# A change to a kernel

A Trainium2 kernel in raw Bass. Each change is traced through the code before it is run; then its result is given, and at the end why.

## The inputs

The reference program's inputs, by name, type and shape:

~~~text
x: float32 [4, 256, 128]
ctx_1024: float32 [4, 1601, 128]
L0_attn_Wq: float32 [128, 128]
L0_attn_Wk: float32 [128, 128]
L0_attn_Wv: float32 [128, 128]
L0_attn_Wb: float32 [4, 128]
L0_attn_conv_q: float32 [128, 4]
L0_attn_conv_k: float32 [128, 4]
L0_attn_conv_v: float32 [128, 4]
L0_attn_fir_s: float32 [4, 32, 3]
L0_attn_fir_m: float32 [4, 32, 15]
L0_attn_fir_l: float32 [4, 32, 63]
L0_attn_gate_w: float32 [4, 5, 128]
L0_attn_gate_b: float32 [4, 5]
L0_attn_log_temp: float32 [4, 1]
L0_attn_eps_param: float32 [4, 1]
L0_attn_norm_w: float32 [32]
L0_attn_Wo: float32 [128, 128]
L0_xattn_w_cq: float32 [128]
L0_xattn_b_cq: float32 []
L0_xattn_w_c: float32 [128]
L0_xattn_b_c: float32 []
L0_xattn_w_q: float32 [128]
L0_xattn_b_q: float32 []
L0_xattn_W_l: float32 [128, 512]
L0_xattn_b_l: float32 [128]
L0_ffn_gamma: float32 [128]
L0_ffn_beta: float32 [128]
L0_ffn_Wg: float32 [8, 128]
L0_ffn_bg: float32 [8]
L0_ffn_W1: float32 [8, 512, 128]
L0_ffn_b1: float32 [8, 512]
L0_ffn_W2: float32 [8, 128, 512]
L0_ffn_b2: float32 [8, 128]
L1_attn_w_qkv: float32 [128, 384]
L1_attn_b_qkv: float32 [384]
L1_attn_w_out: float32 [128, 128]
L1_attn_b_out: float32 [128]
L1_xattn_g_norm: float32 [128]
L1_xattn_null_kv: float32 [2, 64]
L1_xattn_Wq: float32 [128, 1024]
L1_xattn_Wkv: float32 [128, 2048]
L1_xattn_q_scale: float32 [64]
L1_xattn_k_scale: float32 [64]
L1_xattn_Wout: float32 [1024, 128]
L1_xattn_g_out: float32 [128]
L1_ffn_gate_w: float32 [128, 24]
L1_ffn_gate_b: float32 [24]
L1_ffn_w1: float32 [24, 128, 512]
L1_ffn_b1: float32 [24, 512]
L1_ffn_w2: float32 [24, 512, 128]
L1_ffn_b2: float32 [24, 128]
L2_attn_W_disp: float32 [128, 256]
L2_attn_W_val: float32 [128, 128]
L2_attn_rel_pos_emb: float32 [64, 16]
L2_attn_W_strain: float32 [16, 16]
L2_attn_W_pos: float32 [16, 16]
L2_attn_W_bond: float32 [16, 1]
L2_attn_W_dmg: float32 [16, 16]
L2_attn_b_dmg: float32 [16]
L2_attn_W_dmg_out: float32 [16, 1]
L2_attn_b_dmg_out: float32 [1]
L2_attn_W_cproj: float32 [128, 128]
L2_xattn_Wq: float32 [128, 128]
L2_xattn_bq: float32 [128]
L2_xattn_Wk: float32 [128, 128]
L2_xattn_bk: float32 [128]
L2_xattn_Wv: float32 [128, 128]
L2_xattn_bv: float32 [128]
L2_xattn_Wo: float32 [128, 128]
L2_xattn_bo: float32 [128]
L2_ffn_Wqkv: float32 [6, 128, 3072]
L2_ffn_q_scale: float32 [6, 64]
L2_ffn_k_scale: float32 [6, 64]
L2_ffn_Wo: float32 [6, 1024, 128]
L2_ffn_ln_g: float32 [6, 128]
L2_ffn_ln_b: float32 [6, 128]
L2_ffn_W1: float32 [6, 128, 682]
L2_ffn_b1: float32 [6, 682]
L2_ffn_W2: float32 [6, 341, 128]
L2_ffn_b2: float32 [6, 128]
L3_attn_Wr: float32 [128, 128]
L3_attn_Wk: float32 [128, 128]
L3_attn_Wv: float32 [128, 128]
L3_attn_Ww: float32 [128, 128]
L3_attn_Wo: float32 [128, 128]
L3_xattn_Wq1: float32 [16, 128, 8]
L3_xattn_bq1: float32 [16, 8]
L3_xattn_Wk1: float32 [16, 128, 8]
L3_xattn_bk1: float32 [16, 8]
L3_xattn_Wv1: float32 [16, 128, 8]
L3_xattn_bv1: float32 [16, 8]
L3_xattn_Wo1: float32 [128, 128]
L3_xattn_bo1: float32 [128]
L3_xattn_Wq2: float32 [16, 128, 8]
L3_xattn_bq2: float32 [16, 8]
L3_xattn_Wk2: float32 [16, 128, 8]
L3_xattn_bk2: float32 [16, 8]
L3_xattn_Wv2: float32 [16, 128, 8]
L3_xattn_bv2: float32 [16, 8]
L3_xattn_Wo2: float32 [128, 128]
L3_xattn_bo2: float32 [128]
L3_ffn_w_up: float32 [512, 128]
L3_ffn_w_down: float32 [128, 512]
~~~

## The kernel

This version passes the check below. Parts that the changes do not touch are left out, as marked.

~~~python
from contextlib import ExitStack
import numpy as np
import concourse.bass as bass
from concourse import mybir
F32 = mybir.dt.float32
U32 = mybir.dt.uint32
ALU = mybir.AluOpType
ACT = mybir.ActivationFunctionType
AX = mybir.AxisListType
P = 128
B = 4
T = 256
D = 128
NT = B * T // P
TB = T // P
S = 1601
BANK = 512
class Counter:
    def __init__(self, place, name, per=1, ahead=0):
        self.sem = place.semaphore(name)
        self.per, self.ahead = per, ahead
    def nth(self, n, it=0):
        return it * self.per + (n + self.ahead)
# ... lines 24 to 34 left out
    def sbuf(self, name, shape, dt=F32):
        return self.ctx.enter_context(self.nc.sbuf_tensor(f"{self.name}_{name}", shape, dt))
# ... lines 37 to 41 left out
    def counter(self, name, per=1, ahead=0):
        return Counter(self, name, per, ahead)
class Model:
    def __init__(self, nc, ctx, dram):
        place = Place(nc, ctx, "model")
        self.nc, self.dram, self.place = nc, dram, place
# ... lines 48 to 57 left out
    def sbuf(self, name, shape, dt=F32):
        return self.ctx.enter_context(self.m.nc.sbuf_tensor(f"{self.name}_{name}", shape, dt))
    def counter(self, name):
        return self.m.place.counter(f"{self.name}_{name}")
# ... lines 62 to 66 left out
        place = Place(nc, ctx, "load")
# ... lines 68 to 91 left out
def post_norm(m, early, last=False):
# ... lines 93 to 95 left out
    with ExitStack() as ctx:
        place = Place(nc, ctx, "norm")
# ... lines 98 to 100 left out
        shift = place.sbuf("shift", [P, NT])
# ... lines 102 to 180 left out
        place = Place(nc, ctx, "rows")
# ... lines 182 to 227 left out
CH = T // 32
# ... lines 229 to 251 left out
FIRS = ((0, 3), (1, 15), (5, 63))
FIR_SETS = 21
def delta_project(m, early, kT, kqT, vbT, gates, total):
    nc = m.nc
    H = 4
    Q, K, V, BETA = 0, 1, 2, 3
    with ExitStack() as ctx:
        place = Place(nc, ctx, "proj")
# ... lines 260 to 310 left out
        at = {V: ps[0][:, 0:2, :], K: ps[0][:, 2:4, :], Q: ps[1][:, 0:2, :], BETA: ps[1][:, 2:4, :]}
# ... lines 312 to 334 left out
        def _(pe):
# ... lines 336 to 355 left out
            def filtered(f, half, sets):
                first, taps = FIRS[f]
# ... lines 358 to 396 left out
        def _(act):
            act.activation(xpad[:, :, 3:], by_batch(m.XT[:, :]), ACT.Copy).then_inc(padded.sem, 1)
# ... lines 399 to 525 left out
def delta_inverse(m, kT, kqT, vbT, u, k, wT, attnT):
    nc = m.nc
    H = 4
    LEVELS = 5
    with ExitStack() as ctx:
        place = Place(nc, ctx, "tiles")
# ... lines 532 to 539 left out
        vb = place.sbuf("vb", [P, CH, P])
# ... lines 541 to 623 left out
        def _(act):
            for i, (to, v) in enumerate(((k, ps[0][:, 0:2, :]), (kb, ps[1][:, 0:2, :]), (vb, ps[1][:, 2:4, :]))):
                act.wait_ge(turned.sem, turned.nth(i + 1))
                act.activation(to[:, :, :].rearrange("p c x -> p (c x)"), v.rearrange("p k x -> p (k x)"), ACT.Copy).then_inc(rows_taken.sem, 1)
            for g in range(2):
                act.wait_ge(grams_made.sem, grams_made.nth(g + 1))
                act.activation(by32(raw, g), out_of(g, 0, P), ACT.Copy).then_inc(raw_ready.sem, 1)
            for s in range(1, LEVELS):
                for g in range(2):
                    act.wait_ge(M_made.sem, M_made.nth(2 * (s - 1) + g + 1))
                    act.activation(inv[:, 4 * g:4 * g + 4, :], ps[g][:, :, 2 * P:3 * P], ACT.Copy)
                    act.activation(by32(M1, g), out_of(g, 0, P), ACT.Copy).then_inc(M_ready.sem, 1)
# ... lines 636 to 664 left out
def delta_scan(m, kqT, k, u, wT, attnT, gates, total):
    nc = m.nc
    H = 4
    with ExitStack() as ctx:
        place = Place(nc, ctx, "scan")
# ... lines 670 to 746 left out
        def _(act):
            act.wait_ge(o_made.sem, o_made.nth(CH))
            act.activation(delta[:, :, :].rearrange("p (t c) d -> p c t d", c=4),
                           ps_w[:, :, 32:32 + 2 * P].rearrange("p c (t d) -> p c t d", d=P), ACT.Copy).then_inc(o_taken.sem, 1)
# ... lines 751 to 762 left out
        def _(dve):
# ... lines 764 to 776 left out
            later = delta[:, 1:, :].rearrange("p c (h d) -> p c h d", d=32)
# ... lines 778 to 797 left out
NORM_RANGE = float(2 ** 20)
# ... lines 799 to 805 left out
    for to, source in loads:
# ... lines 807 to 810 left out
def context_attention(m, early, QT, OT, neg_max, scale=1.0, choose=0, w=None, cols=None, out_bias=None, wq=None):
# ... lines 812 to 836 left out
    with ExitStack() as ctx:
        place = Place(nc, ctx, "context")
        keys, w_in, first_in = early.keys, early.w_in, early.first_in
        rows = place.sbuf("rows", [P, 2, KC, D + 1])
        KT = place.sbuf("KT", [P, 2, S]) if choose else keys
        probs = place.sbuf("probs", [P, 2, S])
        rest = place.sbuf("rest", [P, 2, S]) if choose else None
# ... lines 844 to 958 left out
        def _(act):
            act.wait_ge(w_in.sem, w_in.nth(16 * early.small))
            for e in plan:
# ... lines 962 to 965 left out
                elif kind == "k":
                    c0, c1 = PIECES[i]
                    act.activation(KT[:, n % 2, c0:c1], full(act, e)[:, 0:c1 - c0], ACT.Identity, bias=cols[:, 1:2]).then_inc(taken.sem, 1)
# ... lines 969 to 971 left out
                elif kind == "t":
                    slot = full(act, e)
                    lo, hi = GROUPS[i]
                    if hi < KC:
                        act.activation(PT[:, n % 2, lo:hi, :].rearrange("p c x -> p (c x)"), slot, ACT.Copy).then_inc(taken.sem, 1)
                    else:
                        act.activation(PT[0:LAST, n % 2, lo, :], slot[0:LAST, 0:P], ACT.Copy).then_inc(taken.sem, 1)
                elif kind == "v":
                    act.wait_ge(inv_ready.sem, inv_ready.nth(n + 1))
                    act.activation(O[:, n % 2, :], ps_o[:, 0:D], ACT.Copy, scale=inv[:, n:n + 1]).then_inc(o_taken.sem, 1)
                elif kind == "ot":
                    act.wait_ge(ot_made.sem, ot_made.nth(n + 1))
                    act.activation(OT[:, n * P:(n + 1) * P], ps_t[:, 0:P], ACT.Copy).then_inc(ot_taken.sem, 1)
# ... lines 985 to 987 left out
        def _(pool):
            pool.memset(rows[:, :, :, D:D + 1], 1.0).then_inc(ones_ready.sem, 1)
            if choose:
                for n in range(NT):
# ... lines 992 to 995 left out
                    pool.tensor_tensor(probs[:, n % 2, :], probs[:, n % 2, :], rest[:, n % 2, :], ALU.mult).then_inc(masked.sem, 1)
# ... lines 997 to 1040 left out
def bidaf(m, early):
    nc = m.nc
    with ExitStack() as outer:
# ... lines 1044 to 1049 left out
        with ExitStack() as ctx:
# ... lines 1051 to 1103 left out
            def _(act):
# ... lines 1105 to 1107 left out
                act.activation(m.Y[:, :, :], ps_y[:, :, :].rearrange("p h (t d) -> p (h t) d", d=D), ACT.Copy).then_inc(first_taken.sem, 1)
# ... lines 1109 to 1159 left out
    early.before = early.sbuf("before", [P, P])
    early.below = early.sbuf("below", [P, E, E])
    early.own = early.sbuf("own", [P, 1])
# ... lines 1163 to 1181 left out
def moe(m, early, name, E, normed):
    nc = m.nc
    F = 512
    FC = F // P
    HALVES = B * T // BANK
    PAIRS = 2 * B * T
# ... lines 1188 to 1195 left out
    with ExitStack() as ctx:
        place = Place(nc, ctx, "moe")
# ... lines 1198 to 1203 left out
        number, before, below, own, spare, home = early.number, early.before, early.below, early.own, early.spare, early.home
# ... lines 1205 to 1208 left out
        at = place.sbuf("at", [P, NT, 8], U32)
        atf = place.sbuf("atf", [P, NT, 8])
        gate = place.sbuf("gate", [P, NT, 2])
        first = place.sbuf("first", [P, NT, E])
# ... lines 1213 to 1215 left out
        slot = place.sbuf("slot", [P, NT, 2])
# ... lines 1217 to 1326 left out
        def _(dve):
# ... lines 1328 to 1375 left out
            dve.tensor_tensor(both[:, :, :], first[:, :, :], second[:, :, :], ALU.add).then_inc(both_ready.sem, 1)
# ... lines 1377 to 1414 left out
            dve.tensor_scalar(chosen[:, :], expert[:, :], own[:, 0:1], None, ALU.is_equal).then_inc(chosen_ready.sem, 1)
# ... lines 1416 to 1436 left out
            dve.tensor_tensor(first[:, :, :], first[:, :, :], second[:, :, :], ALU.add).then_inc(gates_ready.sem, 1)
# ... lines 1438 to 1491 left out
        def _(pe):
# ... lines 1493 to 1531 left out
            def up(t):
# ... lines 1533 to 1540 left out
            def down(t):
# ... lines 1542 to 1570 left out
def early_narrow(m, early, a):
    H, G, K = 4, 4, a.keys
# ... lines 1573 to 1576 left out
    early.wo = early.sbuf("wo", [P, D])
# ... lines 1578 to 1598 left out
def narrow_attention(m, early, a, qsrc, result=None, following=None):
    nc = m.nc
    H, DH, G = 4, 8, 4
    K = a.keys
# ... lines 1603 to 1609 left out
    if a.context:
        pieces = [(0, 512), (512, 1024), (1024, 1536)]
        rest = (1536, K)
# ... lines 1613 to 1629 left out
    def context_events():
# ... lines 1631 to 1639 left out
        def put(at, key, *e):
            later = [p for p in places if p >= at]
# ... lines 1642 to 1692 left out
    with ExitStack() as ctx:
        place = Place(nc, ctx, "narrow")
        qk, cols, wv, wo, rows = early.qk, early.cols, early.wv, early.wo, early.rows
# ... lines 1696 to 1765 left out
        def _(sp):
# ... lines 1767 to 1769 left out
            if following is not None:
# ... lines 1771 to 1773 left out
                for h in range(H):
                    for k in range(2):
                        sp.dma_start(following.KQ[32 * h + DH:32 * h + DH + 1, k, :, 0:S], m.dram["c_ones"]).then_inc(following.ones_in.sem, 16)
            if a.context:
                for b in range(B):
# ... lines 1779 to 1782 left out
                    for g in range(G):
                        for h in range(H):
                            at = DH * (H * g + h)
                            sp.dma_start(KQ[32 * h:32 * h + DH, b % 2, g, :], close[at:at + DH, :]).then_inc(KQ_in[b % 2].sem, 16)
# ... lines 1787 to 1914 left out
        def _(act):
# ... lines 1916 to 1918 left out
            for e in plan:
# ... lines 1920 to 1948 left out
                elif kind == "take":
# ... lines 1950 to 1952 left out
                    act.activation(OTx[:, :], ps_o[:, 0:T], ACT.Copy).then_inc(pv_taken.sem, 1)
# ... lines 1954 to 2043 left out
    early.wo = early.sbuf("wo", [P, 8, D])
    early.null = early.sbuf("null", [P, 2, 256])
    early.gains = early.sbuf("gains", [P, 2])
# ... lines 2047 to 2062 left out
        place = Place(nc, ctx, "cosine")
# ... lines 2064 to 2067 left out
def wide_attention(m, early, xnT):
    nc = m.nc
    K = S + 1
# ... lines 2071 to 2132 left out
    with ExitStack() as ctx:
        place = Place(nc, ctx, "wide")
        wq, wk, wv, wo = early.wq, early.wk, early.wv, early.wo
        null, gains, source = early.null, early.gains, early.source
# ... lines 2137 to 2162 left out
        taken_act = place.counter("taken_act")
# ... lines 2164 to 2173 left out
        def wait_taken(engine, e):
            engine.wait_ge(taken_by(e).sem, taken_by(e).nth(side_rank[e]))
        def wait_made(engine, e):
            i = rank[e] % RING
            engine.wait_ge(made[i].sem, made[i].nth(rank[e] // RING + 1))
# ... lines 2179 to 2209 left out
        def _(pe):
            pe.wait_ge(cleared.sem, cleared.nth(2))
            pe.wait_ge(w_in.sem, w_in.nth(16 * 6))
            for e in plan:
                kind, n, i = e
                if kind in ("s1", "s2"):
                    s, pair, tile = n // 4, n % 4 // 2, n % 2
                    if n % 4 == 0 and kind == "s1":
                        wait_taken(pe, ("kt", s, KU - 1))
                        wait_taken(pe, ("qt", s, 0))
# ... lines 2220 to 2301 left out
        def _(act):
            act.preload_act_table_set("natural_log_exp_and_others")
            act.wait_ge(cleared.sem, cleared.nth(2))
            for e in plan:
                kind, n, i = e
                if kind in ("k", "q"):
# ... lines 2308 to 2310 left out
                    act.activation(raw[0:rows, u, 0:wide], bank[0:rows, 0:wide], ACT.Copy).then_inc(taken.sem, 1)
                elif kind == "v" and not by_dve(e):
# ... lines 2313 to 2316 left out
                    act.activation(V[0:rows, n % 2, 2 * i:2 * i + many, :], bank[0:rows, 0:wide].rearrange("p (c v) -> p c v", v=256), ACT.Copy)\
                       .then_inc(taken.sem, 1)
                elif kind == "kt":
# ... lines 2320 to 2322 left out
                    act.activation(KQ[:, n % 2, :, 2 * i * P:2 * i * P + wide],
                                   bank[:, 0:2 * many * P].rearrange("p (a c) -> p a c", a=2)[:, :, 0:wide], ACT.Copy).then_inc(taken.sem, 1)
                elif kind == "root":
# ... lines 2326 to 2344 left out
                elif kind == "turn" and not by_dve(e):
                    to, src, taken = take_turn(act, e)
                    act.activation(to, src, ACT.Copy).then_inc(taken.sem, 1)
                elif kind == "take":
# ... lines 2349 to 2351 left out
                    act.activation(OT[:, n // 4 % 2, n % 4, :], bank[:, 0:P], ACT.Copy).then_inc(taken.sem, 1)
# ... lines 2353 to 2382 left out
        def _(dve):
            dve.wait_ge(w_in.sem, w_in.nth(16 * 6))
            dve.tensor_scalar(gains[:, 0:1], gains[:, 0:1], gains[:, 1:2], 8.0 * NORM_RANGE, ALU.mult, ALU.mult)
            dve.drain().then_inc(cleared.sem, 1)
            dve.wait_ge(cleared.sem, cleared.nth(2))
            for e in plan:
                kind, n, i = e
                if kind == "sum":
# ... lines 2391 to 2398 left out
                elif kind == "root":
# ... lines 2400 to 2408 left out
                elif kind == "qt":
                    bank, taken = full(dve, e)
                    dve.tensor_scalar(KQ[:, n % 2, :, K:], bank[:, :].rearrange("p (a c) -> p a c", a=2), gains[:, 0:1], None, ALU.mult)\
# ... lines 2412 to 2444 left out
                elif kind == "wo":
# ... lines 2446 to 2455 left out
        place = Place(nc, ctx, "rows")
# ... lines 2457 to 2489 left out
def normed_columns(m, early, xnT):
    nc = m.nc
    with ExitStack() as ctx:
        place = Place(nc, ctx, "normed")
# ... lines 2494 to 2505 left out
        def _(dve):
# ... lines 2507 to 2520 left out
            for half in range(2):
                dve.wait_ge(turned.sem, turned.nth(half + 1))
                cols = slice(half * BANK, (half + 1) * BANK)
# ... lines 2524 to 2549 left out
def peridynamic(m, early):
    nc = m.nc
    J = 64
    H = 16
    E = 16
    G = 2
# ... lines 2556 to 2574 left out
def peridynamic_project(m, early, moved, value, pos, mask, b_out):
    nc = m.nc
    G, J, PAD = 2, 64, 63
    with ExitStack() as ctx:
        place = Place(nc, ctx, "project")
# ... lines 2580 to 2595 left out
        def _(pe):
            pe.wait_ge(w_in.sem, w_in.nth(16 * 6))
            for n, (what, i, half) in enumerate(jobs):
                cols = slice(half * BANK, (half + 1) * BANK)
# ... lines 2600 to 2613 left out
        def _(dve):
            dve.memset(moved[:, :, :, :, 0:PAD], 0.0)
            dve.memset(value[:, :, 0:PAD], 0.0)
            for n, (what, i, half) in enumerate(jobs):
                dve.wait_ge(product_ready.sem, product_ready.nth(n + 1))
                cols = slice(half * BANK, (half + 1) * BANK)
                batches = slice(2 * half, 2 * half + 2)
# ... lines 2621 to 2630 left out
def peridynamic_bonds(m, moved, pos, b_dmg, logits, damage):
    nc = m.nc
    G, J, PAD, JB = 2, 64, 63, 16
# ... lines 2634 to 2645 left out
    def first(jb):
# ... lines 2647 to 2650 left out
    rank = [sum(by_pool(k) == by_pool(i) for k in range(i + 1)) for i in range(NU)]
    with ExitStack() as ctx:
        place = Place(nc, ctx, "bonds")
# ... lines 2654 to 2669 left out
        def sides(i):
            g, jb, p, c = units[i]
            j, t0 = jb * JB + 4 * c + p, first(jb)
# ... lines 2673 to 2704 left out
        def _(act):
            act.preload_act_table(ACT.Gelu)
            act.wait_ge(cleared.sem, cleared.nth(1))
            for kind, i in plan:
                if kind == "unit":
                    g, jb, p, c = units[i]
                    j, t0 = jb * JB + 4 * c + p, first(jb)
# ... lines 2712 to 2718 left out
                elif kind == "take":
                    g, jb = blocks[i]
                    t0 = first(jb)
# ... lines 2722 to 2724 left out
                    for k in range(2):
                        for half in range(2):
                            ins = act.activation(rows[:, k, 2 * half:2 * half + 2, t0:T],
                                                 ps[:, k, half, 0:2 * (T - t0)].rearrange("p (b t) -> p b t", b=2), ACT.Copy)
                    ins.then_inc(rows_taken.sem, 1)
        @block.tensor
        def _(pe):
            pe.wait_ge(out4_in.sem, out4_in.nth(16))
            for kind, i in plan:
                if kind == "unit":
                    g, jb, p, c = units[i]
                    t0 = first(jb)
# ... lines 2737 to 2753 left out
def peridynamic_gather(m, mask, b_out, weights, damage, value):
    nc = m.nc
    J, H, JB = 64, 16, 8
# ... lines 2757 to 2760 left out
    with ExitStack() as ctx:
        place = Place(nc, ctx, "gather")
# ... lines 2763 to 2796 left out
        def first(jb):
# ... lines 2798 to 2816 left out
        def _(pe):
# ... lines 2818 to 2837 left out
            def spread_out(n):
# ... lines 2839 to 2845 left out
                t0 = first(jb)
                for r in range(2):
                    row = slice(64 * q + 32 * r, 64 * q + 32 * r + 32)
# ... lines 2849 to 2852 left out
            def add(n):
# ... lines 2854 to 2857 left out
                t0 = first(jb)
                for s in range(2):
                    c = 2 * (n % 2) + s
                    for r in range(4):
                        row = slice(32 * r, 32 * r + 32)
# ... lines 2863 to 2896 left out
        def _(act):
# ... lines 2898 to 2901 left out
            def take(n, t, k):
                act.wait_ge(w_turned.sem, w_turned.nth(n + 1))
                act.activation(turn_of(k, t), ps_w[:, n % 4, :].rearrange("p (b t) -> p b t", b=4), ACT.Copy)\
                   .then_inc(wT_act.sem, 1)
            for t in range(HALF):
                act.wait_ge(shifted_dve.sem, shifted_dve.nth(t + 1))
                act.activation(weights[:, t, :, :], weights[:, t, :, :], ACT.Exp).then_inc(exp_ready.sem, 1)
                act.activation(damage[:, HALF + t, :, :], damage[:, HALF + t, :, :], ACT.Copy, scale=-10.0).then_inc(scaled.sem, 1)
# ... lines 2910 to 2918 left out
            for half in range(2):
# ... lines 2920 to 2922 left out
                for r in range(4):
                    ins = act.activation(sums[:, r, :], ps_o[:, r, :], ACT.Copy)
# ... lines 2925 to 2950 left out
        def _(dve):
            def shift(t):
# ... lines 2953 to 2971 left out
            shift(0)
            shift(1)
            for t in range(HALF - 2):
                invert(t)
                shift(t + 2)
# ... lines 2977 to 2981 left out
            for n, (half, jb, o, q) in enumerate(units):
# ... lines 2983 to 2989 left out
                t0 = first(jb)
# ... lines 2991 to 3017 left out
        place = Place(m.nc, ctx, "topk")
# ... lines 3019 to 3022 left out
WIN = 32
def early_local(m, early):
    DH, FC = 64, 3
    FP = FC * P
    early.factors = early.sbuf("factors", [P, TB, 4, DH])
    early.mask = early.sbuf("mask", [P, TB, DH])
    early.wqkv = early.sbuf("wqkv", [P, 2, 3072])
    early.wo = early.sbuf("wo", [P, 2, 8, D])
    early.gains = early.sbuf("gains", [P, 2, 4, DH])
    early.up = early.sbuf("up", [P, 2, 2 * FP + 2 * FC + 3])
    early.down = early.sbuf("down", [P, 2, FC, D])
    early.tables_in = early.counter("tables_in")
    early.qkv_in = [early.counter(f"qkv_in{i}") for i in range(2)]
    early.gains_in = [early.counter(f"gains_in{i}") for i in range(2)]
    early.out_in = [early.counter(f"out_in{i}") for i in range(2)]
    early.gate_in = [early.counter(f"gate_in{i}") for i in range(2)]
    early.load(early.qkv_in[0], early.wqkv[:, 0, :], m.dram["L2_ffn_qkv"][0, :, :])
    early.load(early.tables_in, early.factors[:, :, :, :], m.dram["c_factors"])
    early.load(early.gains_in[0], early.gains[:, 0, :, :], m.dram["L2_ffn_gains"][0:1, :, :].broadcast_to([P, 4, DH]))
    early.load(early.tables_in, early.mask[:, :, :], m.dram["L2_ffn_mask"])
    early.load(early.out_in[0], early.wo[:, 0, :, :], m.dram["L2_ffn_out"][0, :, :, :])
    early.load(early.gate_in[0], early.up[:, 0, :], m.dram["L2_ffn_up"][0, :, :])
    early.load(early.gate_in[0], early.down[:, 0, :, :], m.dram["L2_ffn_down"][0, :, :, :])
def local_transformer(m, early):
    with ExitStack() as ctx:
        place = Place(m.nc, ctx, "layers")
# ... lines 3049 to 3051 left out
def local_layers(m, early, Z):
    nc = m.nc
    LAYERS = 6
    H, DH, PAIRS = 16, 64, 8
    SLOTS = 4
    ROUNDS = LAYERS * NT
    GROUPS = LAYERS * B
    FC = 3
    FP = FC * P
    BIAS = 2 * FP
# ... lines 3062 to 3075 stand in the diff
    OF_GROUP = ("xs", "gm", "ga", "gb", "gv", "gx", "gd", "sh")
    def exists(e):
        kind, n = e
        if kind == "table":
            return n < LAYERS
        if kind == "xs":
            return 0 <= n < GROUPS - B
# ... lines 3083 to 3089 stand in the diff
    def last_round(g):
        return 2 * g + 1
    with ExitStack() as ctx:
        place = Place(nc, ctx, "local")
        xs = place.sbuf("xs", [P, B, WIN + T])
        KT = place.sbuf("KT", [P, 8, 2, WIN + T])
        factors, mask, wqkv, wo, gains, up, down = early.factors, early.mask, early.wqkv, early.wo, early.gains, early.up, early.down
        tables_in, qkv_in, gains_in, out_in, gate_in = early.tables_in, early.qkv_in, early.gains_in, early.out_in, early.gate_in
        eps = place.sbuf("eps", [P, 1])
        table = place.sbuf("table", [P, 2, TB, 4, DH])
        sq = place.sbuf("sq", [P, 2, H, DH])
        turn1 = place.sbuf("turn1", [P, 2, 2, H, DH])
# ... lines 3102 to 3108 stand in the diff
        inv = place.sbuf("inv", [P, 2, PAIRS, 2])
        PT = place.sbuf("PT", [P, PAIRS, P])
        O = place.sbuf("O", [P, PAIRS, 2, DH])
        OT = place.sbuf("OT", [P, PAIRS, P])
        shifted = place.sbuf("shifted", [P, T])
        centred = place.sbuf("centred", [P, T])
# ... lines 3115 to 3123 left out
        taken_act = place.counter("taken_act")
# ... lines 3125 to 3129 left out
        rotated = place.counter("rotated")
        masked_ready = place.counter("masked_ready")
        lowered = place.counter("lowered")
        probs_ready = place.counter("probs_ready")
        shifted_ready = place.counter("shifted_ready")
        squares_ready = place.counter("squares_ready")
# ... lines 3136 to 3141 stand in the diff
            engine.wait_ge(made[r % SLOTS].sem, made[r % SLOTS].nth(r // SLOTS + 1))
        def full(engine, e):
            wait_made(engine, e)
            return ps[rank[e] % SLOTS]
        def wait_taken(engine, e):
            side = taken_dve if e[0] in BY_DVE else taken_act
            engine.wait_ge(side.sem, side.nth(side_rank[e]))
        def empty(pe, e):
            r = rank[e]
            if r >= SLOTS:
                wait_taken(pe, units[r - SLOTS])
# ... lines 3153 to 3179 stand in the diff
            for e in plan:
                kind, n = e
                if e not in rank:
                    continue
                l, b, u = n // NT, n % NT // TB, n % TB
                if kind in OF_GROUP:
                    l, b = n // B, n % B
                i = l % 2
                if kind == "q":
                    if n % NT == 0:
                        wait_layer(pe, qkv_in, l)
                    if u == 0:
                        pe.wait_ge(xs_ready.sem, xs_ready.nth(2 if l == 0 else 2 + 2 * ((l - 1) * B + b + 1)))
                elif kind in ("qt", "kt"):
                    pe.wait_ge(rotated.sem, rotated.nth(2 * n + 1 + (kind == "qt")))
                elif kind == "s":
                    wait_taken(pe, ("qt", n))
# ... lines 3197 to 3203 stand in the diff
                elif kind == "wo":
                    if n % NT == 0:
                        wait_layer(pe, out_in, l)
                    wait_taken(pe, ("ot", n))
                elif kind == "gm":
                    pe.wait_ge(shifted_ready.sem, shifted_ready.nth(2 * n + 2))
                elif kind == "gv":
                    pe.wait_ge(squares_ready.sem, squares_ready.nth(n + 1))
                elif kind == "ga":
                    if b == 0:
                        wait_layer(pe, gate_in, l, 2)
                    pe.wait_ge(xn_ready.sem, xn_ready.nth(n + 1))
                elif kind == "gd":
                    wait_taken(pe, ("gb", n))
                slot, ready = empty(pe, e)
                if kind in ("q", "k"):
                    at = (kind == "k") * H * DH
# ... lines 3221 to 3232 stand in the diff
                    v = v.rearrange("p h d -> p (h d)") if kind in ("qt", "kt") else v.rearrange("p a h d -> p (a h d)")
                    for p in range(PAIRS):
                        mm = pe.transpose(slot[:, p // 4, (p % 4) * P:(p % 4 + 1) * P], v[:, p * P:(p + 1) * P], m.ident[:, :])
                elif kind in ("s", "o"):
                    for p in range(PAIRS):
                        for j in range(4):
                            w = 4 * u + j
# ... lines 3240 to 3246 stand in the diff
                    for p in range(PAIRS):
                        mm = pe.matmul(slot[:, 0, 0:P], wo[:, i, p, :], OT[:, p, :], start=(p == 0), stop=(p == PAIRS - 1))
                elif kind == "gm":
                    mm = pe.matmul(slot[:, 0, 0:T], m.ones[:, :], shifted[:, :], start=True, stop=True)
                elif kind == "gv":
                    mm = pe.matmul(slot[:, 0, 0:T], m.ones[:, :], squares[:, :], start=True, stop=True)
                elif kind in ("ga", "gb"):
                    for j, f in enumerate((0, 1) if kind == "ga" else (2,)):
                        for side in range(2):
                            mm = pe.matmul(slot[:, side, j * T:(j + 1) * T], up[:, i, side * FP + f * P:side * FP + (f + 1) * P], centred[:, :],
                                           start=True, stop=True, skip_group_check=True)
                elif kind == "gd":
                    for f in range(FC):
                        mm = pe.matmul(slot[:, 0, 0:T], down[:, i, f, :], h[:, f, :], start=(f == 0), stop=(f == FC - 1))
                mm.then_inc(ready.sem, 1)
        @block.scalar
        def _(act):
            act.preload_act_table_set("natural_log_exp_and_others")
            act.activation(xs[0:D // 2, :, WIN:], m.XT[0:D // 2, :].rearrange("p (b t) -> p b t", t=T), ACT.Copy).then_inc(xs_ready.sem, 1)
            act.wait_ge(cleared.sem, cleared.nth(1))
            for e in plan:
# ... lines 3268 to 3277 left out
                elif kind == "root":
                    if ("ga", (n - 6) // 2) in rank and n % 2 == 0:
# ... lines 3280 to 3284 left out
                elif kind in ("qt", "pt", "ot"):
                    slot = full(act, e)
                    to = {"qt": QT, "pt": PT, "ot": OT}[kind]
                    if n >= 1:
                        wait_made(act, ({"qt": "s", "pt": "o", "ot": "wo"}[kind], n - 1))
                    act.activation(to[:, :, :].rearrange("p a c -> p (a c)"), slot[:, :, :].rearrange("p i c -> p (i c)"), ACT.Copy)\
                       .then_inc(taken_act.sem, 1)
                elif kind == "kt":
                    slot = full(act, e)
                    if u == 0 and n >= 2 * TB:
                        wait_made(act, ("s", n - TB - 1))
# ... lines 3296 to 3307 stand in the diff
                       .then_inc(probs_ready.sem, 1)
                elif kind == "sh":
                    wait_taken(act, ("wo", last_round(n)))
                    act.activation(shifted[0:D // 2, :], Z[0:D // 2, tokens(n)], ACT.Copy).then_inc(shifted_ready.sem, 1)
                elif kind == "gv":
                    slot = full(act, e)
                    act.activation(rstd[:, :], slot[:, 0, 0:T], ACT.Ln, bias=eps[:, 0:1], scale=1.0 / D).then_inc(taken_act.sem, 1)
                    act.drain()
                    act.activation(rstd[:, :], rstd[:, :], ACT.Exp, scale=-0.5).then_inc(rstd_ready.sem, 1)
                elif kind in ("ga", "gb"):
                    if kind == "ga" and b == 0:
                        wait_layer(act, gate_in, l, 2)
                    slot = full(act, e)
                    for j, f in enumerate((0, 1) if kind == "ga" else (2,)):
                        a = act.activation(gate[:, f, :], slot[:, 1, j * T:(j + 1) * T], ACT.Gelu, bias=up[:, i, BIAS + FC + f:BIAS + FC + f + 1])
                    a.then_inc(gelu_ready.sem, 1)
                elif kind == "xs":
                    wait_taken(act, ("gd", n))
                    act.activation(xs[0:D // 2, b, WIN:], Z[0:D // 2, tokens(n)], ACT.Copy).then_inc(xs_ready.sem, 1)
        @block.gpsimd
        def _(pool):
# ... lines 3329 to 3334 stand in the diff
                if kind in ("q", "k"):
                    j = int(kind == "k")
                    wait_taken(pool, e)
                    pool.tensor_tensor(turn1[:, n % 2, j, :, :], turn1[:, n % 2, j, :, :], turn2[:, j, :, :], ALU.add)
                    if j:
                        pool.drain().then_inc(added.sem, 1)
                elif kind in ("root", "rest"):
                    j = int(kind == "root")
# ... lines 3343 to 3345 left out
                    by = ss[:, n % 2, j, :].rearrange("p (h o) -> p h o", o=1).broadcast_to([P, H, DH])
                    pool.tensor_tensor(v, v, by, ALU.mult).then_inc(rotated.sem, 1)
                elif kind == "s":
                    pool.wait_ge(masked_ready.sem, masked_ready.nth(n + 1))
                    v = masked[:, n % 2, :, :, :].rearrange("p h a d -> p (h a) d")
                    over = top[:, n % 2, :, :].rearrange("p h (a o) -> p (h a) o", o=1).broadcast_to([P, H, DH])
# ... lines 3352 to 3356 left out
        def _(dve):
            def make_table(l):
                wait_layer(dve, gains_in, l)
                dve.tensor_tensor(table[:, l % 2, :, :, :], factors[:, :, :, :],
                                  gains[:, l % 2, :, :].rearrange("p (o c) d -> p o c d", o=1).broadcast_to([P, TB, 4, DH]), ALU.mult)\
                   .then_inc(table_ready.sem, 1)
            dve.memset(xs[D // 2:, :, WIN:WIN + 1], 0.0)
            dve.memset(shifted[D // 2:, 0:1], 0.0)
            dve.wait_ge(cleared.sem, cleared.nth(1))
            dve.tensor_copy(xs[D // 2:, :, WIN + 1:], m.XT[D // 2:, :].rearrange("p (b t) -> p b t", t=T)[:, :, 0:T - 1]).then_inc(xs_ready.sem, 1)
# ... lines 3367 to 3370 left out
            for e in plan:
# ... lines 3372 to 3378 left out
                elif kind in ("q", "k"):
# ... lines 3380 to 3387 left out
                    dve.tensor_tensor(turn1[:, n % 2, j, :, :], v, factor(0, 0, DH), ALU.mult)
                    dve.tensor_tensor(turn2[:, j, :, 0:32], v[:, :, 32:], factor(1, 0, 32), ALU.mult)
                    dve.tensor_tensor(turn2[:, j, :, 32:], v[:, :, 0:32], factor(1, 32, 64), ALU.mult).then_inc(taken_dve.sem, 1)
                elif kind == "sum":
# ... lines 3392 to 3395 left out
                elif kind == "s":
                    slot = full(dve, e)
                    both = masked[:, n % 2, :, :, :].rearrange("p h a d -> p (h a) d")
                    dve.tensor_tensor(both, of_heads(slot[:, :, :]),
                                      mask[:, u, :].rearrange("p (o d) -> p o d", o=1).broadcast_to([P, H, DH]), ALU.add)\
# ... lines 3401 to 3403 left out
                elif kind == "exp":
# ... lines 3405 to 3410 left out
                elif kind == "o":
                    slot = full(dve, e)
                    if n >= 1:
                        wait_made(dve, ("ot", n - 1))
                    dve.tensor_tensor(O[:, :, :, :].rearrange("p a h d -> p h a d"),
                                      slot[:, :, :].rearrange("p h (a d) -> p h a d", d=DH),
                                      inv[:, n % 2, :, :].rearrange("p a (h o) -> p h a o", o=1).broadcast_to([P, 2, PAIRS, DH]), ALU.mult)\
                       .then_inc(taken_dve.sem, 1)
                elif kind == "wo":
# ... lines 3420 to 3429 left out
                elif kind == "gx":
                    if b == 0:
                        wait_layer(dve, gate_in, l, 2)
                    dve.wait_ge(rstd_ready.sem, rstd_ready.nth(n + 1))
                    dve.scalar_tensor_tensor(out=centred[:, :], in0=centred[:, :], scalar=up[:, i, NORM:NORM + 1], in1=rstd[:, :], op0=ALU.mult, op1=ALU.mult)
                    dve.drain()
                    dve.tensor_scalar(centred[:, :], centred[:, :], up[:, i, NORM + 1:NORM + 2], None, ALU.add).then_inc(xn_ready.sem, 1)
                elif kind in ("ga", "gb"):
                    dve.wait_ge(gelu_ready.sem, gelu_ready.nth(2 * n + 1 + (kind == "gb")))
                    slot = ps[rank[e] % SLOTS]
                    for j, f in enumerate((0, 1) if kind == "ga" else (2,)):
                        a = dve.scalar_tensor_tensor(out=h[:, f, :], in0=slot[:, 0, j * T:(j + 1) * T], scalar=up[:, i, BIAS + f:BIAS + f + 1],
                                                     in1=gate[:, f, :], op0=ALU.add, op1=ALU.mult)
                    a.then_inc(taken_dve.sem, 1)
                elif kind == "gd":
# ... lines 3445 to 3447 left out
                    dve.scalar_tensor_tensor(out=to, in0=slot[:, 0, 0:T], scalar=up[:, i, NORM + 2:NORM + 3], in1=to, op0=ALU.add, op1=ALU.add)\
                       .then_inc(taken_dve.sem, 1)
                elif kind == "xs":
                    dve.drain()
                    dve.tensor_copy(xs[D // 2:, b, WIN + 1:], Z[D // 2:, n % B * T:(n % B + 1) * T - 1]).then_inc(xs_ready.sem, 1)
# ... lines 3453 to 3460 left out
def linear_recurrence(m, early):
    nc = m.nc
    HALVES = B * T // BANK
    with ExitStack() as ctx:
        place = Place(nc, ctx, "recur")
# ... lines 3466 to 3486 left out
        def _(pe):
            pe.wait_ge(w_in.sem, w_in.nth(16 * (len(RECUR) + 1)))
            for n in range(4 * HALVES):
                i, half = n // HALVES, n % HALVES
                cols = slice(half * BANK, (half + 1) * BANK)
# ... lines 3492 to 3495 left out
            for half in range(HALVES):
                cols = slice(half * BANK, (half + 1) * BANK)
# ... lines 3498 to 3501 left out
            for t in range(NT):
                tok = slice(t * P, (t + 1) * P)
# ... lines 3504 to 3507 left out
        def _(act):
            for n in range(4 * HALVES):
                i, half = n // HALVES, n % HALVES
                cols = slice(half * BANK, (half + 1) * BANK)
                act.wait_ge(product_ready.sem, product_ready.nth(n + 1))
                act.activation([kT, vT, dT, rT][i][:, cols], ps[:, n % 2, :], ACT.Sigmoid if i >= 2 else ACT.Copy)\
# ... lines 3514 to 3517 left out
        def _(dve):
            dve.wait_ge(product_taken.sem, product_taken.nth(4 * HALVES))
            dve.tensor_scalar(dT[:, :], dT[:, :], 0.99, None, ALU.mult)
            for half in range(HALVES):
                cols = slice(half * BANK, (half + 1) * BANK)
# ... lines 3523 to 3525 left out
            for b in range(B):
                tok = slice(b * T, (b + 1) * T)
# ... lines 3528 to 3552 left out
def early_ternary(m, early):
    FC = 4
# ... lines 3555 to 3558 left out
def ternary_ffn(m, early):
    nc = m.nc
    F = 512
    FC = F // P
    with ExitStack() as ctx:
        place = Place(nc, ctx, "ternary")
# ... lines 3565 to 3597 left out
        def _(dve):
# ... lines 3599 to 3628 left out
            for n in range(2 * FC):
                half, f = n // FC, n % FC
                cols = slice(half * BANK, (half + 1) * BANK)
# ... lines 3632 to 3654 left out
        def _(pe):
# ... lines 3656 to 3671 left out
            for t in range(NT):
                tok = slice(t * P, (t + 1) * P)
# ... lines 3674 to 3695 left out
def narrow_layout(wq, wk, wv, wo, bq, bk, bv, bo, close=False):
# ... lines 3697 to 3706 left out
    return {"qk": np.concatenate([side(wq), side(wk)], axis=2), "v": wv, "o": wo.reshape(D, D),
# ... lines 3708 to 3711 left out
def attention_inputs(x):
# ... lines 3713 to 3731 left out
    put("L1_xattn", q=x["L1_xattn_Wq"].reshape(D, 4, 256), k=kv[:, 0:1024].reshape(D, 4, 256), v=kv[:, 1024:].reshape(D, 4, 256), null=null,
        out=x["L1_xattn_Wout"].reshape(8, P, D).transpose(1, 0, 2),
        gains=np.stack([np.tile(x["L1_xattn_q_scale"], 2), np.tile(x["L1_xattn_k_scale"], 2)], axis=1))
# ... lines 3735 to 3747 left out
    made["L2_ffn_qkv"] = and_first(np.concatenate([w[:, :, 0:2048], by_parity], axis=2))
    made["L2_ffn_out"] = and_first(x["L2_ffn_Wo"].reshape(6, 8, P, D).transpose(0, 2, 1, 3))
    gains = [a for k in "qk" for g in [x[f"L2_ffn_{k}_scale"]] for a in (g, np.roll(g, 32, axis=1))]
    made["L2_ffn_gains"] = and_first(np.stack(gains, axis=1))
# ... lines 3752 to 3759 left out
    made["L2_ffn_up"] = np.concatenate(sides + columns, axis=2)
    made["L2_ffn_down"] = pad(x["L2_ffn_W2"], 1).reshape(6, 3, P, D).transpose(0, 2, 1, 3)
# ... lines 3762 to 3792 left out
def expert_inputs(x):
    made = {}
    for name, w1, w2 in [("L0_ffn", "W1", "W2"), ("L1_ffn", "w1", "w2")]:
        up = x[f"{name}_{w1}"]
        down = x[f"{name}_{w2}"]
        down = down.reshape(down.shape[0], -1, P, D).transpose(0, 2, 1, 3).reshape(down.shape[0], P, -1)
        made[f"{name}_w12"] = np.concatenate([up, down], axis=2)
# ... lines 3800 to 3803 left out
def constants():
    i = np.arange(P)
    half = np.arange(0, 64, 2, dtype=np.float32)
# ... lines 3807 to 3812 left out
    up = NORM_RANGE ** 0.5
    factors = np.stack([8 * up * cos * scale, 8 * up * sin * scale, up * cos / scale, up * sin / scale], axis=1)
    r, c = i[:, None] % 32, np.arange(32)[None, :]
    lower = [(r // (2 * s) == c // (2 * s)) & (r // s % 2 == 1) & (c // s % 2 == 0) for s in (1, 2, 4, 8, 16)]
    first = (r % 2 == 0) & (c == r + 1)
    levels = np.stack([-1.0 * a for a in [first] + lower[1:]] + [1.0 * (r <= c)], axis=1)
# ... lines 3819 to 3850 left out
def kernel(**inputs):
    import concourse.bacc as bacc
    from concourse.bass_utils import run_bass_kernel_spmd
# ... lines 3854 to 3863 left out
    arrays, dram = {}, {}
# ... lines 3865 to 3867 left out
        dram[name] = nc.dram_tensor(f"in_{name}", a.shape, mybir.dt.from_np(a.dtype), kind="ExternalInput").ap()
# ... lines 3869 to 3872 left out
~~~

## The check

Each version is built for the chip and then run in the instruction-level simulator with its race detector on. The run must end, and the outputs must be finite and agree with the reference within bounds. A version can fail by a data race, a semaphore race, a deadlock, NaN or inf, wrong values, a read of memory that it has not written, or a refusal by the build. The simulator fills memory that was never written with NaN and refuses most reads of bytes that still belong to an earlier tile.

## Change 1, to the kernel above

~~~diff
--- before.py
+++ after.py
@@ -3062,14 +3062,14 @@
     NORM = BIAS + 2 * FC
     def rounds():
         for r in range(ROUNDS + 7):
-            yield from [("q", r), ("kt", r - 1), ("exp", r - 2), ("va", r)]
+            yield from [("q", r), ("kt", r - 1), ("exp", r - 2)]
             if r % 2:
                 shift, last = (r - 5) // 2, (r - 7) // 2
                 yield from [("gm", shift), ("k", r), ("pt", r - 2), ("gd", last), ("qt", r - 1), ("sum", r), ("ot", r - 3), ("xs", last),
-                            ("root", r), ("vb", r), ("gv", shift), ("s", r - 1), ("rest", r), ("wo", r - 3), ("o", r - 2), ("gx", shift)]
+                            ("root", r), ("v", r), ("gv", shift), ("s", r - 1), ("rest", r), ("wo", r - 3), ("o", r - 2), ("gx", shift)]
             else:
                 g = (r - 6) // 2
-                yield from [("k", r), ("pt", r - 2), ("ga", g), ("gb", g), ("qt", r - 1), ("sum", r), ("ot", r - 3), ("root", r), ("vb", r),
+                yield from [("k", r), ("pt", r - 2), ("ga", g), ("gb", g), ("qt", r - 1), ("sum", r), ("ot", r - 3), ("root", r), ("v", r),
                             ("s", r - 1), ("rest", r), ("wo", r - 3), ("o", r - 2), ("sh", (r - 4) // 2)]
             if r % NT == 4:
                 yield ("table", r // NT + 1)
@@ -3083,7 +3083,7 @@
         return 0 <= n < (GROUPS if kind in OF_GROUP else ROUNDS)
     plan = [e for e in rounds() if exists(e)]
     BY_DVE = ("q", "k", "o", "s", "wo", "gm", "ga", "gb", "gd")
-    BY_ACT = ("pt", "qt", "kt", "va", "vb", "ot", "gv")
+    BY_ACT = ("pt", "qt", "kt", "v", "ot", "gv")
     units = [e for e in plan if e[0] in BY_DVE + BY_ACT]
     rank = {e: i for i, e in enumerate(units)}
     side_rank = {e: sum((f[0] in BY_DVE) == (e[0] in BY_DVE) for f in units[:i + 1]) for i, e in enumerate(units)}
@@ -3102,7 +3102,7 @@
         turn2 = place.sbuf("turn2", [P, 2, H, DH])
         ss = place.sbuf("ss", [P, 2, 2, H])
         QT = place.sbuf("QT", [P, PAIRS, P])
-        V2 = place.sbuf("V2", [P, 3, 4, BANK])
+        V2 = place.sbuf("V2", [P, 3, 2, 2, BANK])
         masked = place.sbuf("masked", [P, 2, 2, PAIRS, DH])
         top = place.sbuf("top", [P, 2, 2, PAIRS])
         probs = place.sbuf("probs", [P, 2, PAIRS, 2, DH])
@@ -3136,6 +3136,7 @@
         rstd_ready = place.counter("rstd_ready")
         xn_ready = place.counter("xn_ready")
         gelu_ready = place.counter("gelu_ready")
+        V_copied = [place.counter(f"V_copied{k}") for k in range(3)]
         block = ctx.enter_context(nc.Block())
         def wait_made(engine, e):
             r = rank[e]
@@ -3153,27 +3154,48 @@
             return ps[r % SLOTS], made[r % SLOTS]
         def wait_layer(engine, arrived, l, many=1):
             engine.wait_ge(arrived[l % 2].sem, arrived[l % 2].nth(16 * many * (l // 2 + 1)))
+        def copies(n):
+            return sum(16 * (6 if r % TB else 4) for r in range(n % 3, n + 1, 3))
         def of_heads(v):
             return v.rearrange("p i c -> p (i c)").rearrange("p (h d) -> p h d", d=DH)
         def tokens(g):
             return slice(g % B * T, (g % B + 1) * T)
         @block.sync
         def _(sp):
-            for l in range(1, LAYERS):
-                i = l % 2
+            def project_weights(l):
                 if l >= 2:
-                    wait_made(sp, ("vb", (l - 1) * NT - 1))
-                sp.dma_start(wqkv[:, i, :], m.dram["L2_ffn_qkv"][l, :, :]).then_inc(qkv_in[i].sem, 16)
+                    wait_made(sp, ("v", (l - 1) * NT - 1))
+                sp.dma_start(wqkv[:, l % 2, :], m.dram["L2_ffn_qkv"][l, :, :]).then_inc(qkv_in[l % 2].sem, 16)
                 if l >= 2:
                     sp.wait_ge(table_ready.sem, table_ready.nth(l - 1))
-                sp.dma_start(gains[:, i, :, :], m.dram["L2_ffn_gains"][l:l + 1, :, :].broadcast_to([P, 4, DH])).then_inc(gains_in[i].sem, 16)
+                sp.dma_start(gains[:, l % 2, :, :], m.dram["L2_ffn_gains"][l:l + 1, :, :].broadcast_to([P, 4, DH])).then_inc(gains_in[l % 2].sem, 16)
+            def out_weights(l):
                 if l >= 2:
                     wait_made(sp, ("wo", (l - 1) * NT - 1))
-                sp.dma_start(wo[:, i, :, :], m.dram["L2_ffn_out"][l, :, :, :]).then_inc(out_in[i].sem, 16)
+                sp.dma_start(wo[:, l % 2, :, :], m.dram["L2_ffn_out"][l, :, :, :]).then_inc(out_in[l % 2].sem, 16)
+            def gate_weights(l):
                 if l >= 2:
                     wait_taken(sp, ("gd", (l - 1) * B - 1))
-                sp.dma_start(up[:, i, :], m.dram["L2_ffn_up"][l, :, :]).then_inc(gate_in[i].sem, 16)
-                sp.dma_start(down[:, i, :, :], m.dram["L2_ffn_down"][l, :, :, :]).then_inc(gate_in[i].sem, 16)
+                sp.dma_start(up[:, l % 2, :], m.dram["L2_ffn_up"][l, :, :]).then_inc(gate_in[l % 2].sem, 16)
+                sp.dma_start(down[:, l % 2, :, :], m.dram["L2_ffn_down"][l, :, :, :]).then_inc(gate_in[l % 2].sem, 16)
+            project_weights(1)
+            out_weights(1)
+            gate_weights(1)
+            for n in range(ROUNDS):
+                l, u, k = n // NT, n % TB, n % 3
+                wait_taken(sp, ("v", n))
+                for hp in range(2):
+                    first, later = slice(64 * hp, 64 * hp + 32), slice(64 * hp + 32, 64 * hp + 64)
+                    sp.dma_start(V2[later, k, :, 0, :], V2[first, k, :, 1, :]).then_inc(V_copied[k].sem, 16)
+                    sp.dma_start(V2[first, k, 1, 0, :], V2[later, k, 0, 1, :]).then_inc(V_copied[k].sem, 16)
+                    if u:
+                        sp.dma_start(V2[first, k, 0, 0, :], V2[later, (n - 1) % 3, 1, 1, :]).then_inc(V_copied[k].sem, 16)
+                if l >= 1 and l + 1 < LAYERS and n % NT == 3:
+                    out_weights(l + 1)
+                if l >= 1 and l + 1 < LAYERS and n % NT == 6:
+                    gate_weights(l + 1)
+                if n % NT == NT - 1 and 2 <= l + 2 < LAYERS:
+                    project_weights(l + 2)
         @block.tensor
         def _(pe):
             pe.wait_ge(cleared.sem, cleared.nth(1))
@@ -3197,7 +3219,8 @@
                 elif kind == "pt":
                     pe.wait_ge(probs_ready.sem, probs_ready.nth(n + 1))
                 elif kind == "o":
-                    wait_taken(pe, ("vb", n))
+                    pe.wait_ge(V_copied[n % 3].sem, V_copied[n % 3].nth(copies(n)))
+                    wait_taken(pe, ("v", n))
                     wait_taken(pe, ("pt", n))
                 elif kind == "ot":
                     wait_taken(pe, ("o", n))
@@ -3221,12 +3244,12 @@
                     for j in range(2):
                         mm = pe.matmul(slot[:, j, :], xs[:, b, WIN + u * P:WIN + (u + 1) * P], wqkv[:, i, at + j * BANK:at + (j + 1) * BANK],
                                        start=True, stop=True)
-                elif kind in ("va", "vb"):
+                elif kind == "v":
                     for j in range(2):
-                        w = 4 * u + 2 * (kind == "vb") + j
+                        own = WIN + u * P + 64 * j
                         for hp in range(2):
                             at = 2 * H * DH + hp * BANK
-                            mm = pe.matmul(slot[64 * hp:64 * hp + 64, j, :], xs[:, b, WIN * w:WIN * w + 64], wqkv[:, i, at:at + BANK],
+                            mm = pe.matmul(slot[64 * hp:64 * hp + 64, j, :], xs[:, b, own:own + 64], wqkv[:, i, at:at + BANK],
                                            start=True, stop=True, skip_group_check=True)
                 elif kind in ("qt", "kt", "pt", "ot"):
                     v = {"qt": turn1[:, n % 2, 0], "kt": turn1[:, n % 2, 1], "pt": probs[:, n % 2], "ot": O[:, :, :, :]}[kind]
@@ -3240,7 +3263,7 @@
                             for hp in range(2):
                                 half = slice(64 * hp, 64 * hp + 64)
                                 left = QT if kind == "s" else PT
-                                right = KT[half, p, b % 2, WIN * w:WIN * w + 64] if kind == "s" else V2[half, n % 3, j, 64 * p:64 * p + 64]
+                                right = KT[half, p, b % 2, WIN * w:WIN * w + 64] if kind == "s" else V2[half, n % 3, j // 2, j % 2, 64 * p:64 * p + 64]
                                 mm = pe.matmul(slot[32 * j:32 * j + 32, hp, 64 * p:64 * p + 64], left[half, p, 32 * j:32 * j + 32],
                                                right, start=True, stop=True, skip_group_check=True)
                 elif kind == "wo":
@@ -3296,12 +3319,12 @@
                     act.activation(KT[:, :, b % 2, WIN + u * P:WIN + (u + 1) * P],
                                    slot[:, :, :].rearrange("p i c -> p (i c)").rearrange("p (a c) -> p a c", c=P), ACT.Copy)\
                        .then_inc(taken_act.sem, 1)
-                elif kind in ("va", "vb"):
+                elif kind == "v":
                     slot = full(act, e)
-                    j = 2 * (kind == "vb")
-                    if n >= 3 and kind == "va":
+                    if n >= 3:
                         wait_made(act, ("o", n - 3))
-                    act.activation(V2[:, n % 3, j:j + 2, :], slot[:, :, :], ACT.Copy).then_inc(taken_act.sem, 1)
+                        act.wait_ge(V_copied[(n - 2) % 3].sem, V_copied[(n - 2) % 3].nth(copies(n - 2)))
+                    act.activation(V2[:, n % 3, :, 1, :], slot[:, :, :], ACT.Copy).then_inc(taken_act.sem, 1)
                 elif kind == "exp":
                     act.wait_ge(lowered.sem, lowered.nth(n + 1))
                     act.activation(probs[:, n % 2, :, :, :].rearrange("p a h d -> p h a d"), masked[:, n % 2, :, :, :], ACT.Exp)\
@@ -3329,6 +3352,7 @@
             pool.memset(xs[:, :, 0:WIN], 0.0)
             pool.memset(eps[:, :], 1e-5)
             pool.memset(KT[:, :, :, 0:WIN], 0.0)
+            pool.memset(V2[:, :, 0, 0, :], 0.0)
             pool.drain().then_inc(cleared.sem, 1)
             for e in plan:
                 kind, n = e
~~~

### Trace

1. Hunks in order.
 - Plan: units `("va", r)` and `("vb", r)` become one `("v", r)` at vb's old place. `BY_ACT` follows, and the ranks over the four PSUM slots shift.
 - `V2` goes from `[P,3,4,BANK]` to `[P,3,2,2,BANK]`.
 - New semaphores are `V_copied[0..2]`, with `copies(n)` giving the target.
 - The sync queue is rewritten: weight loads sit inside a round loop, with SBUF-to-SBUF copies in V2.
 - PE: "o" waits on `V_copied`; "v" projects 64 own tokens per bank; "o" reads `V2[half, n % 3, j // 2, j % 2, ...]`.
 - ScalarE: one copy goes to `V2[:, n % 3, :, 1, :]`, with an added wait.
 - Pool: it clears `V2[:, :, 0, 0, :]`.

2. Space and shapes. Both V2 shapes hold 6144 fp32 per partition, so growth is nil. The ScalarE copy takes [128,2,512] to [128,2,512]. The memset is [128,3,512] in SBUF, legal for Pool. The PE output `slot[64 * hp:64 * hp + 64, j, :]` keeps its form, 512 columns in one bank. `own` tops out at 32+128+64 = 224, so `own + 64` = 288 = WIN+T, which is in bounds.

3. Does each window get the right rows? Window w pairs chunk w-1 (rows 0-31) with chunk w (rows 32-63). For bank j the projection gives chunks 4u+2j and 4u+2j+1, exactly odd window 4u+2j+1, stored at parity 1.
 - The even window's own rows come from `V2[later, k, :, 0, :] <- V2[first, k, :, 1, :]`, which is chunk 4u+2j.
 - Window 4u+2's earlier rows are `V2[later, k, 0, 1, :]`, chunk 4u+1.
 - Window 4u's earlier rows, for u=1, are `V2[later, (n - 1) % 3, 1, 1, :]`, chunk 4(u-1)+3 = 4u-1.
 The PE index (j//2, j%2) maps j=0..3 to windows 4u..4u+3. All match.

4. What about window 0, u=0? Nothing copies into `V2[first, k, 0, 0, :]` then. n=0 uses slot 0 and n=2 slot 2, both cleared. n=4 uses slot 1, where n=1 left chunk 3; n=6 uses slot 0, holding n=3's. The old code produced zeros there from `xs[:, :, 0:WIN]`. The stale values are finite V rows from an earlier group. They matter only if the probabilities for the padding columns are nonzero. The mask is `[P, TB, DH]`, indexed `mask[:, u, :]`, and added to scores before `ACT.Exp`. A causal rule inside 32-token windows is the same for u=0 and u=1; only the absent predecessor of window 0 differs, so a TB dimension points to masked padding columns. A large negative mask makes exp zero, and zero times finite is zero. The line building the mask is not printed, so this remains the main uncertainty. NaN is excluded by the memset for the first uses.

5. Semaphore targets. Per round the loop over hp issues 2·2 = 4 DMAs for u=0 and 2·3 = 6 for u=1, each +16. `copies(0)`=64, `copies(1)`=96, `copies(2)`=64, `copies(3)`=64+96=160, `copies(4)`=96+64=160. `copies(47)` sums rounds 2,5,...,47: 8 even and 8 odd, 16·80 = 1280. Each equals the whole issued total on its semaphore.

6. Could a later round's increments meet an earlier wait? The Trainium skill's DMA page warns that in-flight DMAs sharing a semaphore can fill a partial count. Here the next DMAs on `V_copied[n%3]` are those of n+3, issued after `wait_taken(sp, ("v", n))` for n+3. That take follows `wait_made(act, ("o", n - 3))`, which follows PE's full wait for round n. ScalarE's wait on `copies(n-2)` precedes v(n+1), whose copies are the next increments there. Both are ordered.

7. Do the six DMAs of one round need mutual order? They write (later,:,0), (first,1,0), (first,0,0), and read only parity 1. hp halves are disjoint partitions. No read depends on a sibling's write. Dim 0 carries the partitions on both sides, with runs of 2048 bytes, as the DMA rules require.

8. Can ScalarE overwrite a source still being copied? v(3) writes slot 0 parity 1, which round 1's DMA reads. ScalarE waits `V_copied[1] >= copies(1)` = 96 first. v(5) writes slot 2, read by round 3; it waits `copies(3)` = 160 on semaphore 0. v(4) writes slot 1: round 2 has u=0 and reads no neighbour, and round 1's own copies are closed through o(1). v(47) writes slot 2; round 45's copies are waited for. For n<3 the slots are fresh.

9. Can a copy overwrite what PE is reading? Round n's copies follow v(n), which follows made o(n-3), the slot's last reader. PE o(n) waits for both copies and v(n). The memset precedes `cleared`, which ScalarE waits for before any v, and sync comes after v. Those hazards close.

10. Weight loads. `project_weights(l)` waits for made v of (l-1)·8-1, the last PE reader of the parity's wqkv, after its q and k in the plan. It is issued at n=(l-2)·8+7, for layers 2..5. `out_weights(2)` runs at n=11 and waits for wo(7), plan round 10. `gate_weights(2)` runs at n=14 and waits for gd(3), round 13. Layer 5's three loads are issued at n=31, 35 and 38, before round 40. Layer 1's loads carry no wait, as before. Totals per load semaphore are unchanged.

11. Deadlock? Sync waiting at n=11 for wo(7) needs only copies through about round 8, already issued. At n=14, gd(3) in round 13 needs at most o(11). ScalarE v(n) waits for o(n-3) in plan round n-1 and for copies n-2, both earlier. PE's `empty` waits on unit r-4, and printed takers wait on earlier plan entries: s(n-1), o(n-1), wo(n-1). Merging va into v adds no backward edge. Omitted branches cannot be checked for stale "va"/"vb" names.

12. xs lifetime. xs(g) is rewritten at plan round 2g+7 after gd(g); PE v(2g+1) ran in round 2g+1. ordered through the group's own chain.

13. Weighing. Layout, counts, reuse and progress all close on printed lines. The riskiest access is the neighbour read of slot (n-1)%3, closed by `act.wait_ge(V_copied[(n - 2) % 3].sem, ...)`. The remaining risk is stale padding rows from n=4 on, which would give wrong values if the mask did not cover them; its u dimension suggests it does. The forecast is a pass.

Verdict before the run: it passes the check (chance of passing: 83 in 100).

### Result

The version passed the check.

## Why change 1 passed

A near version failed with a semaphore race:

~~~text
SemaphoreRace: PE (I-26720) waits for semaphore $155 local33_V_own >= 32, which can be met by SP (I-26177) (incremented it to 16), SP (I-26179) (incremented it to 32) and also by SP (I-26182) (incremented it to 48), SP (I-26185) (incremented it to 64): on hardware the wait may pass after either.
~~~

From that version to this one:

~~~diff
--- before.py
+++ after.py
@@ -3137,6 +3137,5 @@
         xn_ready = place.counter("xn_ready")
         gelu_ready = place.counter("gelu_ready")
-        V_own = place.counter("V_own", per=16 * 2)
-        V_prev = [place.counter(f"V_prev{k}", per=16 * (2, 4)[k]) for k in range(2)]
+        V_copied = [place.counter(f"V_copied{k}") for k in range(3)]
         block = ctx.enter_context(nc.Block())
         def wait_made(engine, e):
@@ -3156,4 +3155,6 @@
         def wait_layer(engine, arrived, l, many=1):
             engine.wait_ge(arrived[l % 2].sem, arrived[l % 2].nth(16 * many * (l // 2 + 1)))
+        def copies(n):
+            return sum(16 * (6 if r % TB else 4) for r in range(n % 3, n + 1, 3))
         def of_heads(v):
             return v.rearrange("p i c -> p (i c)").rearrange("p (h d) -> p h d", d=DH)
@@ -3186,8 +3187,8 @@
                 for hp in range(2):
                     first, later = slice(64 * hp, 64 * hp + 32), slice(64 * hp + 32, 64 * hp + 64)
-                    sp.dma_start(V2[later, k, :, 0, :], V2[first, k, :, 1, :]).then_inc(V_own.sem, 16)
-                    sp.dma_start(V2[first, k, 1, 0, :], V2[later, k, 0, 1, :]).then_inc(V_prev[u].sem, 16)
+                    sp.dma_start(V2[later, k, :, 0, :], V2[first, k, :, 1, :]).then_inc(V_copied[k].sem, 16)
+                    sp.dma_start(V2[first, k, 1, 0, :], V2[later, k, 0, 1, :]).then_inc(V_copied[k].sem, 16)
                     if u:
-                        sp.dma_start(V2[first, k, 0, 0, :], V2[later, (n - 1) % 3, 1, 1, :]).then_inc(V_prev[u].sem, 16)
+                        sp.dma_start(V2[first, k, 0, 0, :], V2[later, (n - 1) % 3, 1, 1, :]).then_inc(V_copied[k].sem, 16)
                 if l >= 1 and l + 1 < LAYERS and n % NT == 3:
                     out_weights(l + 1)
@@ -3219,6 +3220,5 @@
                     pe.wait_ge(probs_ready.sem, probs_ready.nth(n + 1))
                 elif kind == "o":
-                    pe.wait_ge(V_own.sem, V_own.nth(0, n + 1))
-                    pe.wait_ge(V_prev[u].sem, V_prev[u].nth(0, n // 2 + 1))
+                    pe.wait_ge(V_copied[n % 3].sem, V_copied[n % 3].nth(copies(n)))
                     wait_taken(pe, ("v", n))
                     wait_taken(pe, ("pt", n))
@@ -3324,6 +3324,5 @@
                     if n >= 3:
                         wait_made(act, ("o", n - 3))
-                        if (n - 2) % TB:
-                            act.wait_ge(V_prev[1].sem, V_prev[1].nth(0, (n - 2) // 2 + 1))
+                        act.wait_ge(V_copied[(n - 2) % 3].sem, V_copied[(n - 2) % 3].nth(copies(n - 2)))
                     act.activation(V2[:, n % 3, :, 1, :], slot[:, :, :], ACT.Copy).then_inc(taken_act.sem, 1)
                 elif kind == "exp":
~~~

The easiest break was counting copy completions on a shared semaphore. In the near version, one `V_own` took increments from every round. PE's o(0) waited for 32, met by SP's 16 and 32. SP needed only `wait_taken(sp, ("v", n))` before issuing round 1's `V_own` copies, so its increments to 48 and 64 could also meet that wait. The message names exactly these four instructions.

Here o(n) waits on `V_copied[n % 3]` for `copies(n)`, the whole total issued there through round n: 64, 96, 64, 160. Rounds n+1 and n+2 use the other two semaphores. Round n+3 returns to this one, but its copies need v(n+3) taken. ScalarE reaches v(n+3) only after `wait_made(act, ("o", n - 3))`, which for that round is o(n), so PE's wait has passed. ScalarE's own wait on `copies(n - 2)` precedes v(n+1), whose copies are the next increments there, and it also protects the neighbour source.

The deciding rule is in the message and in the Trainium skill's DMA page: completions of several DMAs in flight can fill one count. An increment that the wait did not count is safe when it is ordered after the wait or after the increments that the wait counted; with one semaphore per slot, the take of v(n+3) gives that order here. `V_prev[0]` was likely exposed too, since round 2's copies did not wait for o(0) or for round 0's copies; the message does not name it.

On a chip. No chip run of this version is shown, and a pass in the simulator leaves that open.

The trace in hindsight. The forecast was right. Step 6 decided it: it asks whether later increments can meet an earlier wait and closes both waiting engines with the right lines. Step 13 names the neighbour read as riskiest, while the near run failed on the count that step 6 covers. The recount agrees: targets 64, 96, 64, 160, 160 and 1280 for `copies(47)`.

Step 4 rested on a guess about the unprinted mask values, and step 11 left omitted branches open for stale "va"/"vb" names. The pass shows that the outputs stay within bounds under this check with the old rows in the padding half, and that no stale name stops the run.

To carry over. When DMAs of successive rounds count on rotating semaphores, find the next round that increments the same one and the line that holds it until every wait for the current total has passed, or until the increments that those waits count have landed; check that each target is the whole total issued so far.
